# A change to a kernel

A Trainium2 kernel in raw Bass. Each change is traced through the code before it is run; then its result is given, and at the end why.

## The inputs

From the reference program:

~~~python
kernel_name = 'mk_gnn_resnorm_d4_gnn_r8_876eb9'
~~~

The reference program's inputs, by name, type and shape:

~~~text
x: float32 [12500, 64]
src: int32 [212500]
dst: int32 [212500]
edge_attr_3: float32 [212500, 3]
edge_attr_64: float32 [212500, 64]
edge_weight: float32 [212500]
edge_weight_n2: float32 [212500]
L0_gnn_W1: float32 [64, 64]
L0_gnn_b1: float32 [64]
L0_gnn_W2: float32 [64, 64]
L0_gnn_b2: float32 [64]
L1_gnn_W_fc: float32 [64, 64]
L1_gnn_W_fcr: float32 [64, 64]
L1_gnn_loop_W: float32 [64, 64]
L2_gnn_W: float32 [64, 64]
L2_gnn_b: float32 [64]
L2_gnn_deg_coeff: float32 [2]
L2_gnn_coeff_param: float32 [3]
L2_gnn_scale_param: float32 [1]
L3_gnn_Wd1: float32 [3, 64]
L3_gnn_bd1: float32 [64]
L3_gnn_g1: float32 [64]
L3_gnn_b1: float32 [64]
L3_gnn_Wd2: float32 [64, 64]
L3_gnn_bd2: float32 [64]
L3_gnn_g2: float32 [64]
L3_gnn_b2: float32 [64]
L3_gnn_W1: float32 [64, 64]
L3_gnn_W2: float32 [64, 64]
L3_gnn_W3: float32 [64, 64]
~~~

## The kernel

This version passes the check below. Parts that the changes do not touch are left out, as marked.

~~~python
import concourse.bass as bass
from concourse import mybir
from contextlib import ExitStack
F32 = mybir.dt.float32
I32 = mybir.dt.int32
BF16 = mybir.dt.bfloat16
U16 = mybir.dt.uint16
ALU = mybir.AluOpType
ACT = mybir.ActivationFunctionType
AX = mybir.AxisListType
P = 128
F = 64
# ... lines 13 to 17 left out
T = 64
TL = 26
NT = -(-E // (P * 2 * T)) * 2 * T
NCH = NT // T
EP = P * NT
# ... lines 23 to 29 left out
def gnn_resnorm(nc, x_in, src_0, dst_0, attr3_0, attr64_0, attr64T_0, w_0, w2_0, W, out):
    top = ExitStack()
    unique = [0]
    def alloc(ctx, name, shape, dt=F32):
        unique[0] += 1
        return ctx.enter_context(nc.sbuf_tensor(f"{name}_{unique[0]}", shape, dt))
# ... lines 36 to 39 left out
    def sem(name):
        unique[0] += 1
        phase_sems.append(nc.alloc_semaphore(name=f"{name}_{unique[0]}"))
# ... lines 43 to 80 left out
    keep = {o: keeps[:, n, :] for n, o in enumerate("ds")}
# ... lines 82 to 108 left out
    def constants():
# ... lines 110 to 118 left out
        with ExitStack() as c, nc.Block() as block:
            tp = ps(c, "wt_ps", [P, P])
            mean = alloc(c, "mean_d2", [P, 1])
# ... lines 122 to 264 left out
        def dve(self, dve, i, b):
            for k in range(T // KC):
                n = (i * 2 + b) * (T // KC) + k
                if not (isinstance(n, int) and n < 2):
                    dve.wait_ge(self.used, n - 1)
                for d, oh in self.oh[k % 2].items():
                    w = oh.shape[2]
                    v = self.dig[d][:, bass.ds(n * KC, KC)].unsqueeze(2).to_broadcast([P, KC, w])
                    u = self.iota[:, 0:w].unsqueeze(1).to_broadcast([P, KC, w])
                    t = dve.tensor_tensor(oh[:, :, :], v, u, ALU.is_equal)
                t.then_inc(self.ready, 1)
# ... lines 276 to 321 left out
        stored, back = sem("ptr_stored"), sem("ptr_back")
# ... lines 323 to 387 left out
    def sort_edges(first_row, key, second, third, fill=False):
# ... lines 389 to 397 left out
        with ExitStack() as c, nc.Block() as block:
# ... lines 399 to 403 left out
            if fill:
                rows_in = [sem(f"sort_rows{b}") for b in range(2)]
                tail_key, tail_end, tail_row, tail, filled, kept, fprep = (
# ... lines 407 to 422 left out
            idx = [alloc(c, f"sidx{b}", [P, T], I32) for b in range(2)]
# ... lines 424 to 433 left out
            def _(sp):
                def load(i, b):
# ... lines 436 to 440 left out
                    for h in range(2):
                        part = cols(spread, i * 2 + b)[:, h * T // 2:(h + 1) * T // 2, :]
                        sp.dma_start(part, zeros[:, :, :]).then_inc(zd, 16)
                def load_rows(i, b):
                    if not zero(i):
                        sp.wait_ge(moved[b], i * 16 * T)
                    sp.dma_start(recs[b][:, :, 0:F], cols(sums[0:EP, :], chunk(i * 2 + b))).then_inc(rows_in[b], 16)
# ... lines 448 to 464 left out
                sp.wait_ge(zd, 16 * (2 * NCH + 1))
            @block.gpsimd
            def _(pool):
# ... lines 468 to 474 left out
                if fill:
                    pool.iota(pos_i[:, :], pattern=[[1, NT]], base=0, channel_multiplier=NT).then_inc(fprep, 1)
                    pool.wait_ge(tail_key, 16)
                    pool.indirect_dma_start(elast[:, :], None, flat["end_d"].rearrange("(n a) -> n a", a=1),
                                            bass.IndirectOffsetOnAxis(ap=klast[:, 1:2], axis=0)).then_inc(tail_end, 16)
                    pool.wait_ge(tail_end, 16)
                    pool.indirect_dma_start(after[:, 0:F], None, sums,
                                            bass.IndirectOffsetOnAxis(ap=elast[:, 0:1], axis=0)).then_inc(tail_row, 16)
                def scatter(i, b):
# ... lines 484 to 486 left out
                    for j in range(T):
                        if j % (T // 4) == 0:
                            pool.wait_ge(idx_r, (i * 2 + b) * 4 + j // (T // 4) + 1)
                            pool.sem_inc(started, 1)
# ... lines 491 to 495 left out
                for b in range(2):
                    pool.wait_ge(moved[b], NCH // 2 * 16 * T)
            @block.scalar
            def _(act):
                def pack(i, b):
# ... lines 501 to 503 left out
                    for n in range(3):
# ... lines 505 to 507 left out
                        act.activation(d, s, ACT.Copy).then_inc(copied, 1)
                    act.wait_ge(copied, (i * 2 + b + 1) * 3)
                    act.sem_inc(packed, 1)
                def turned(ch, g, z):
# ... lines 512 to 514 left out
                    act.activation(ohT[z][:, :, :], pT[z][:, :, :], ACT.Copy).then_inc(tev, 1)
                def step(i, b):
                    ch = i * 2 + b
                    turned(ch, 0, 0)
                    for g in range(NGP):
                        if g + 1 < NGP:
                            turned(ch, g + 1, (g + 1) % 2)
                        for h in range(2):
                            act.wait_ge(placed, ch * NP2 + 2 * g + h + 2)
                            act.activation(place[:, :], pP[:, :], ACT.Copy).then_inc(pev, 1)
                        if g == (0 if zero(ch) else GF if fill else 3 * NGP // 4):
                            pack(i, b)
                act.wait_ge(placed, 1)
                act.activation(place[:, :], pP[:, :], ACT.Copy).then_inc(pev, 1)
                pairs(act, step)
            @block.vector
            def _(dve):
# ... lines 532 to 535 left out
                dve.sem_inc(const, 1)
# ... lines 537 to 567 left out
                def step(i, b, last=False):
# ... lines 569 to 572 left out
                    for g in range(NGP):
# ... lines 574 to 590 left out
                        if g % 4 == 3:
# ... lines 592 to 595 left out
                            dve.tensor_copy(idx[b][:, 16 * n:16 * n + 16], pos[:, 16 * n:16 * n + 16]).then_inc(idx_r, 1)
                    dve.wait_ge(idx_r, ch * 4 + 4)
                def fill_part(i, b, g):
                    ch = i * 2 + b
                    if g == GF:
                        dve.wait_ge(rows_in[b], i * 16 + 16)
                        dve.wait_ge(kept, ch + 1)
                        c0 = chunk(ch) * T
                        dve.tensor_copy(nxp[:, :], nx[:, bass.ds(c0, T)]).then_inc(fprep, 1)
                        dve.tensor_copy(ec[:, :], epos[:, bass.ds(c0, T)]).then_inc(fprep, 1)
# ... lines 606 to 611 left out
                    if g == FE - 1:
                        t.then_inc(tail, 1)
                        dve.wait_ge(tail, ch + 1)
                        dve.tensor_copy(after[:, :], recs[b][:, 0, 0:F + 1]).then_inc(kept, 1)
                        dve.sem_inc(filled, 1)
                if fill:
                    dve.wait_ge(fprep, 1)
                    dve.tensor_scalar(nx[:, :], share[:, :], 0.0, None, ALU.is_equal).then_inc(fprep, 1)
                    dve.scalar_tensor_tensor(epos[:, :], share[:, :], 0.0, pos_i[:, :], ALU.is_gt, ALU.mult).then_inc(fprep, 1)
# ... lines 621 to 669 left out
                def step(i, b):
                    ch = i * 2 + b
                    turn(ch, 0, b)
                    equal(ch, 0)
                    for g in range(NGP):
                        if g + 1 < NGP:
                            turn(ch, g + 1, b)
                        rows_of(ch, g, 0, b)
                        if g + 1 < NGP:
                            equal(ch, g + 1)
                        rows_of(ch, g, 1, b)
                pairs(pe, step)
    def edge_weights(c, block, free, src_c, dst_c, tiles):
# ... lines 683 to 686 left out
        def _(act):
            link = linker(act, "act")
            act.wait_ge(free, 1)
# ... lines 690 to 694 left out
            act.sem_inc(ax, 1)
# ... lines 696 to 699 left out
        def _(dve):
# ... lines 701 to 705 left out
            dve.sem_inc(ax, 1)
# ... lines 707 to 712 left out
            dve.sem_inc(pr, 1)
# ... lines 714 to 741 left out
    def masks(o, keys, c, block, pt, raw_in=None, src_c=None):
# ... lines 743 to 758 left out
        def _(dve):
# ... lines 760 to 762 left out
            kp = keep[o]
# ... lines 764 to 766 left out
            link(dve.tensor_reduce(out=m[:, :], in_=kp[:, :], op=ALU.min, axis=AX.X))
            link(dve.memset(ab[:, :], 0.0))
            link(dve.tensor_scalar(ab[:, :], ab[:, :], m[:, 0:1], None, ALU.add))
            dve.sem_inc(bc, 1)
# ... lines 771 to 777 left out
            link(dve.tensor_scalar(share[:, :], nx[:, :], -1.0, 1.0, ALU.mult, ALU.add))
            link(dve.tensor_tensor(share[:, :], share[:, :], cnt, ALU.mult))
            link(dve.tensor_scalar(nx[:, :], nx[:, :], NOROW, None, ALU.mult))
            link(dve.tensor_tensor(nx[:, :], nx[:, :], col[:, :], ALU.add))
            link(dve.tensor_reduce(out=m[:, :], in_=nx[:, :], op=ALU.min, axis=AX.X))
            link(dve.tensor_scalar(first_n[:, :], m[:, :], 1.0, None, ALU.add))
            link(dve.tensor_copy(rowf[:, :], rowb[:, :]))
            link(dve.tensor_tensor(m[:, :], m[:, :], rowf[:, :], ALU.add))
            link(dve.tensor_copy(end0[o][:, :], m[:, :]))
            dve.wait_ge(tr, 1)
            link(dve.tensor_copy(aT[o][:, :], pt))
            if src_c is not None:
                dve.sem_inc(done, 1)
                dve.wait_ge(raw_in, 32)
        @block.tensor
        def _(pe):
            pe.wait_ge(bc, 1)
            pe.transpose(pt, ab[:, :], ident[:, :]).then_inc(tr, 1)
        if src_c is not None:
            edge_weights(c, block, done, src_c[:, :], k[1][:, :], [k[0][:, :].bitcast(F32), nx[:, :],
                                                                  col[:, :].bitcast(F32), k[2][:, :].bitcast(F32)])
    def gathers(pool, table, idx, rows, idx_in, rows_in, free, go, w, n):
        def gather(i, b):
            if not isinstance(i, int) or i:
                free(pool, i, b)
            pool.wait_ge(idx_in[b], (i + 1) * 16)
            pool.sem_inc(go, 1)
            for j in range(w):
# ... lines 806 to 811 stand in the diff
        with eng.Fori(1, n // 2) as i:
            step(i, 0)
            step(i, 1)
    class Distances:
        def __init__(self, c, name, first, per, pa, gb, ss):
            S = lambda n: sem(f"dist_{name}_{n}")
            self.first, self.per = first * QUARTER, per
            self.a3_in, self.a3_T, self.a3_s, self.y1, self.y1_s = S("a3_in"), S("a3_T"), S("a3_s"), S("y1"), S("y1_s")
            self.sq, self.ln, self.ge, self.tr, self.ts, self.y2, self.y2_s = (S(n) for n in ("sq", "ln", "ge", "tr", "ts", "y2", "y2_s"))
            self.k, self.stored, self.var, self.sd = S("dve"), S("stored"), S("var"), S("sd")
            self.a3 = alloc(c, "a3", [P, P])
            self.a3T = alloc(c, "a3T", [F + 1, P])
            self.Y, self.SQ = alloc(c, "Y", [P, DW, F]), alloc(c, "SQ", [P, DW, F])
            self.yT = alloc(c, "yT", [P, 4, P])
            self.ss, self.gb, self.pa = ss, gb, pa
# ... lines 827 to 830 left out
        def start(self, dve):
            dve.memset(self.a3[:, :], 0.0).then_inc(self.k, 1)
            dve.memset(self.a3T[:, :], 1.0).then_inc(self.k, 1)
            for n, v in enumerate(("g1", "b1", "g2", "b2")):
                dve.tensor_copy(self.gb[:, n, :], dist_v[v][:, :]).then_inc(self.gb_in, 1)
            dve.wait_ge(self.gb_in, 4)
        def load(self, sp, i, b, k):
# ... lines 838 to 842 left out
            src = attr3_in.rearrange("(p t) f -> p (t f)", p=P)[:, bass.ds(ch * DW * 3 + self.first * 3, DW * 3)]
            sp.dma_start(self.a3[:, 0:DW * 3], src).then_inc(self.a3_in, 16)
        def store(self, sp, i, b, k):
            ch = (i * 2 + b) * self.per + k
            sp.wait_ge(self.ge, ch * 2 + 2)
            sp.dma_start(cols(dists, ch, DW, self.first), self.Y[:, :, :]).then_inc(self.stored, 16)
# ... lines 849 to 875 left out
        def act(self, act, i, b, k):
            self.act_first(act, i, b, k)
            self.act_second(act, i, b, k)
        def act_first(self, act, i, b, k):
            ch = (i * 2 + b) * self.per + k
            act.wait_ge(self.a3_T, ch + 1)
            act.activation(self.a3T[0:F, :], self.pa[0:F, :], ACT.Copy).then_inc(self.a3_s, 1)
# ... lines 883 to 886 left out
            act.activation(flat_(self.Y), flat_(self.p1), ACT.Copy).then_inc(self.y1_s, 1)
# ... lines 888 to 893 left out
            for g in range(2):
                act.wait_ge(self.tr, ch * 2 + g + 1)
                act.activation(self.yT[:, :, :], self.pt[:, :, :], ACT.Copy).then_inc(self.ts, 1)
                act.wait_ge(self.y2, ch * 2 + g + 1)
                act.activation(self.Y[:, 8 * g:8 * g + 8, :].rearrange("p a f -> p (a f)"),
                               self.p2[:, :, :].rearrange("p a f -> p (a f)"), ACT.Copy).then_inc(self.y2_s, 1)
# ... lines 900 to 907 left out
        def dve(self, dve, i, b, part, h):
            ch = (i * 2 + b) * self.per + part
            k = [ch * 12 + 6 * h + 2]
            def link(ins):
                ins.then_inc(self.k, 1)
                k[0] = k[0] + 1
                dve.wait_ge(self.k, k[0])
            Y, ss = self.Y, self.ss
            dve.wait_ge(self.sq, ch * 2 + h + 1)
            link(dve.reduce_sum(ss, self.SQ[:, :, :], axis=AX.X))
            link(dve.tensor_scalar(ss, ss, 1.0 / F, EPS, ALU.mult, ALU.add))
            dve.sem_inc(self.var, 1)
            dve.wait_ge(self.sd, ch * 2 + h + 1)
            link(dve.reciprocal(ss, ss))
            link(dve.tensor_tensor(Y[:, :, :], Y[:, :, :], ss.unsqueeze(2).to_broadcast([P, DW, F]), ALU.mult))
            for n, op in ((2 * h, ALU.mult), (2 * h + 1, ALU.add)):
                v = self.gb[:, n, :].unsqueeze(1).to_broadcast([P, DW, F])
                link(dve.tensor_tensor(Y[:, :, :], Y[:, :, :], v, op))
            dve.sem_inc(self.ln, 1)
# ... lines 927 to 940 left out
    def permute(name, table, to):
        w = table.shape[1]
        idx_in, rows_in, stored = ([sem(f"perm_{name}_{n}{b}") for b in range(2)] for n in ("idx", "rows", "out"))
        go = sem(f"perm_{name}_go")
        with ExitStack() as c, nc.Block() as block:
            idx = [alloc(c, f"idx{b}", [P, T], I32) for b in range(2)]
            rows = [alloc(c, f"rows{b}", [P, T, w]) for b in range(2)]
            @block.sync
            def _(sp):
                def step(i, b):
                    if not isinstance(i, int) or i:
                        sp.wait_ge(rows_in[b], i * 16 * T)
                    sp.dma_start(idx[b][:, :], cols(perm, i * 2 + b)).then_inc(idx_in[b], 16)
                    if not isinstance(i, int) or i or b:
                        store(*((i - 1, 1) if b == 0 else (i, 0)))
                def store(i, b):
                    sp.wait_ge(rows_in[b], (i + 1) * 16 * T)
                    sp.dma_start(cols(to, i * 2 + b), rows[b][:, :, :]).then_inc(stored[b], 16)
                pairs(sp, step)
                store(NCH // 2 - 1, 1)
                for b in range(2):
                    sp.wait_ge(stored[b], NCH // 2 * 16)
            @block.gpsimd
            def _(pool):
                gathers(pool, table, idx, rows, idx_in, rows_in, lambda e, i, b: e.wait_ge(stored[b], i * 16), go, T, NCH)
    @phase
    def turn_attr(table, to):
        W_ = TL // 2 * P
        side_in, stored = ([sem(f"turn_{n}{b}") for b in range(2)] for n in ("in", "out"))
        turned, copied = sem("turn_done"), sem("turn_copied")
        with ExitStack() as c, nc.Block() as block:
# ... lines 972 to 975 left out
            def _(sp):
                def store(ch, i, b):
                    sp.wait_ge(copied, ch + 1)
                    sp.dma_start(to[:, bass.ds(ch * W_, W_)], out_[b][:, :]).then_inc(stored[b], 16)
                def step(i, b):
                    ch = i * 2 + b
                    if not isinstance(i, int) or i:
                        sp.wait_ge(turned, ch - 1)
                    sp.dma_start(side[b][:, :, :], cols(table, ch, TL)).then_inc(side_in[b], 16)
                    if not isinstance(i, int) or i or b:
                        store(ch - 1, i, 1 - b)
# ... lines 987 to 992 left out
                def step(i, b):
                    pe.wait_ge(side_in[b], (i + 1) * 16)
                    if not isinstance(i, int) or i:
                        pe.wait_ge(copied, i * 2 + b - 1)
                    for h in range(TL // 2):
                        t = pe.transpose(pt[b][:, h, :], side[b][:, 2 * h:2 * h + 2, :].rearrange("p a f -> p (a f)"), ident[:, :])
                    t.then_inc(turned, 1)
                pairs(pe, step, NT // TL)
            @block.scalar
            def _(act):
                def step(i, b):
                    act.wait_ge(turned, i * 2 + b + 1)
                    if not isinstance(i, int) or i:
                        act.wait_ge(stored[b], i * 16)
                    act.activation(out_[b][:, :], pt[b][:, 0:TL // 2, :].rearrange("p h e -> p (h e)"), ACT.Copy).then_inc(copied, 1)
# ... lines 1008 to 1017 left out
        for name, table, to in (("w", w_0, w_in), ("w2", w2_0, w2_in)):
# ... lines 1019 to 1024 left out
    def sum_pass(name, o, idx_arr, table, to, last, first, per, mean=False, hist=None, beside=()):
        S = lambda n: [sem(f"{name}_{n}{b}") for b in range(2)]
        idx_in, rows_in, stored = S("idx"), S("rows"), S("stored")
        scanned, carried, go = sem(f"{name}_scanned"), sem(f"{name}_carried"), sem(f"{name}_go")
        shared, meant = sem(f"{name}_shared"), sem(f"{name}_meant")
        with ExitStack() as c, nc.Block() as block:
            idx = [alloc(c, f"idx{b}", [P, T], I32) for b in range(2)]
# ... lines 1032 to 1035 left out
            share_p = held[:, 896:896 + T].bitcast(F32)
            gb = gains[:, 0:2, :].rearrange("p a (b f) -> p (a b) f", f=F)
            dist = Distances(c, name, first, per, pa, gb, ss)
# ... lines 1039 to 1044 left out
            for part in beside:
                part(c, block, gains[0:F + 1, 3, :], cnt)
            @block.sync
            def _(sp):
                def load(i, b):
                    if not isinstance(i, int) or i:
                        sp.wait_ge(rows_in[b], i * 16 * T)
                    sp.dma_start(idx[b][:, :], cols(idx_arr, i * 2 + b)).then_inc(idx_in[b], 16)
                    if per == 1:
                        dist.load(sp, i, b, 0)
                def step(i, b):
                    load(i, b)
                    if not isinstance(i, int) or i or b:
                        bb, ii = (1, i - 1) if b == 0 else (0, i)
                        store(ii, bb)
                    if per == 2:
                        dist.load(sp, i, b, 0)
                def store(i, b):
                    if per == 2:
                        dist.load(sp, i, b, 1)
                        dist.store(sp, i, b, 0)
                    if mean:
                        sp.wait_ge(meant, i * 2 + b + 1)
                    else:
                        sp.wait_ge(scanned, i * 2 + b + 1)
                    sp.dma_start(cols(to[0:EP, :], i * 2 + b), rows[b][:, :, :]).then_inc(stored[b], 16)
                    dist.store(sp, i, b, per - 1)
                pairs(sp, step)
                store(NCH // 2 - 1, 1)
                for b in range(2):
                    sp.wait_ge(stored[b], NCH // 2 * 16)
                sp.wait_ge(dist.stored, NCH * per * 16)
            @block.gpsimd
            def _(pool):
                if cnt:
                    cnt.consts(pool)
                gathers(pool, table, idx, rows, idx_in, rows_in, lambda e, i, b: e.wait_ge(stored[b], i * 16), go, T, NCH)
            @block.tensor
            def _(pe):
                def step(i, b):
                    dist.pe_first(pe, i, b, 0)
                    if cnt:
                        cnt.pe(pe, i, b)
                    dist.pe_second(pe, i, b, 0)
                    if per == 2:
                        dist.pe_first(pe, i, b, 1)
                        dist.pe_second(pe, i, b, 1)
                if cnt:
                    cnt.pe_begin(pe)
                pairs(pe, step)
# ... lines 1095 to 1097 left out
            def _(act):
                def step(i, b):
                    for k in range(per):
                        dist.act(act, i, b, k)
                pairs(act, step)
            @block.vector
            def _(dve):
                dist.start(dve)
                dve.memset(last[:, :], 0.0).then_inc(carried, 1)
                def scan(i, b):
                    ch = i * 2 + b
                    dist.dve(dve, i, b, 0, 0)
                    if cnt:
                        cnt.dve(dve, i, b)
                    dve.wait_ge(rows_in[b], (i + 1) * 16 * T)
                    dve.wait_ge(carried, ch + 1)
                    k = keep_p[:, bass.ds(ch * T, T)]
# ... lines 1115 to 1117 left out
                    t.then_inc(scanned, 1)
                    dve.wait_ge(scanned, ch + 1)
                    dve.tensor_copy(last[:, 0:F], rows[b][:, T - 1, :]).then_inc(carried, 1)
                    if mean:
                        dve.tensor_copy(share_p, share[:, bass.ds(ch * T, T)]).then_inc(shared, 1)
                        dve.wait_ge(shared, ch + 1)
                        dve.wait_ge(carried, ch + 2)
                        w = share_p.unsqueeze(2).to_broadcast([P, T, F])
                        dve.tensor_tensor(rows[b][:, :, :], rows[b][:, :, :], w, ALU.mult).then_inc(meant, 1)
                    dist.dve(dve, i, b, 0, 1)
                    if per == 2:
                        dist.dve(dve, i, b, 1, 0)
                        dist.dve(dve, i, b, 1, 1)
                link = linker(dve, "dve")
                link(dve.tensor_copy(keep_b[:, :], keep[o][:, :]))
                link(dve.tensor_copy(held[:, 0:NT // 2], keep_b[:, :].bitcast(I32)))
                if cnt:
                    cnt.digits(dve, link)
                pairs(dve, scan)
                if cnt:
                    cnt.dve_end(dve, link)
                if mean:
                    dve.tensor_copy(last[:, F:F + 1], last_n[:, :]).then_inc(carried, 1)
    @phase
# ... lines 1142 to 1147 stand in the diff
        go, begun, masked, taken, scanned, carried, shared, out_made, stored = (q(n) for n in (
            "go", "begun", "masked", "taken", "scanned", "carried", "shared", "out_made", "stored"))
# ... lines 1150 to 1161 stand in the diff
                def step(i, b):
                    if not isinstance(i, int) or i:
                        sp.wait_ge(rows_in[b], i * 16 * T)
                    sp.dma_start(idx[b][:, :], cols(idx_arr, i * 2 + b)).then_inc(idx_in[b], 16)
                    dist.load(sp, i, b, 0)
                    if not isinstance(i, int) or i or b:
                        store(*((i - 1, 1) if b == 0 else (i, 0)))
                def store(i, b):
                    dist.store(sp, i, b, 0)
# ... lines 1171 to 1178 stand in the diff
                gathers(pool, table, idx, rows, idx_in, rows_in, lambda e, i, b: e.wait_ge(taken, i * 2 + b - 1), go, T, NCH)
            @block.tensor
            def _(pe):
                def step(i, b):
                    dist.pe_first(pe, i, b, 0)
                    dist.pe_second(pe, i, b, 0)
                pairs(pe, step)
            @block.scalar
            def _(act):
                def step(i, b):
                    ch = i * 2 + b
                    first = isinstance(i, int) and i == 0 and b == 0
                    dist.act(act, i, b, 0)
                    if first:
                        act.wait_ge(begun, 2)
                    else:
                        act.wait_ge(scanned, ch)
                    k = keep[o][:, bass.ds(ch * T, T)].unsqueeze(1).to_broadcast([P, FM, T])
                    act.activation(mask[:, :, 1:TB], k, ACT.Copy).then_inc(masked, 1)
                    act.wait_ge(rows_in[b], (i + 1) * 16 * T)
                    act.wait_ge(carried, ch + 1)
                    if not first:
                        act.wait_ge(out_made, ch)
                    act.activation(FB[:, :, 1:TB], rows[b].rearrange("p t f -> p f t"), ACT.Copy).then_inc(taken, 1)
                    if not mean:
                        if not first:
# ... lines 1205 to 1211 stand in the diff
                dve.memset(mask[:, :, 0:1], 0.0).then_inc(begun, 1)
                dve.memset(last[:, :], 0.0).then_inc(begun, 1)
                dve.memset(FB[:, :, 0], 0.0).then_inc(carried, 1)
                def step(i, b):
                    ch = i * 2 + b
                    first = isinstance(i, int) and i == 0 and b == 0
                    dist.dve(dve, i, b, 0, 0)
                    dist.dve(dve, i, b, 0, 1)
                    if mean:
                        dve.tensor_copy(share_p, share[:, bass.ds(ch * T, T)]).then_inc(shared, 1)
                    dve.wait_ge(masked, ch + 1)
                    dve.wait_ge(taken, ch + 1)
                    dve.wait_ge(carried, ch + 1)
                    for f0, f1 in thirds:
                        x = FB_flat[:, f0 * TB:f1 * TB]
                        t = dve.tensor_tensor_scan(x, mask_flat[:, 0:(f1 - f0) * TB], x, 0.0, ALU.mult, ALU.add)
                    t.then_inc(scanned, 1)
                    dve.wait_ge(scanned, ch + 1)
                    dve.tensor_copy(FB[:, :, 0], FB[:, :, T]).then_inc(carried, 1)
                    if mean:
                        if not first:
                            dve.wait_ge(stored, ch * 16)
# ... lines 1234 to 1243 stand in the diff
    @phase
    def moved_pass(last):
        NB, NM = 3, len(MOVED)
        at = [sum(MOVED[:n]) for n in range(NM)]
        rows_in = [sem(f"moved_rows{b}") for b in range(NB)]
        stored = [sem(f"moved_sums{b}") for b in range(NB)]
        taken, made, keeps_made, keyed, scanned, carried, col_out = (
            sem(f"moved_{n}") for n in ("taken", "consts", "keeps", "last_key", "scanned", "carried", "columns"))
        ends_in, ends_out, all_in, all_out = (sem(f"moved_{n}") for n in ("end_keys", "end_keys_out", "kept", "kept_T"))
        with ExitStack() as c, nc.Block() as block:
            rows = [alloc(c, f"rows{b}", [P, max(MOVED), RW]) for b in range(NB)]
            key0 = alloc(c, "key0", [P, 1], I32)
            held = {n: alloc(c, f"col_{n}", [P, NT], I32) for n in ("edge", "dst", "base")}
            col, till = alloc(c, "col", [P, NT], I32), alloc(c, "till", [P, NT])
# ... lines 1258 to 1261 left out
            kp = keep["s"]
            part = lambda a, n: a.rearrange("(p t) f -> p t f", p=P)[:, at[n]:at[n] + MOVED[n], :]
            @block.sync
            def _(sp):
                def load(n):
                    b = n % NB
                    if n >= NB:
                        sp.wait_ge(taken, 3 * (n - NB + 1))
                        sp.wait_ge(stored[b], n // NB * 16)
                    sp.dma_start(rows[b][:, 0:MOVED[n], :], part(moved_rows[0:EP, :], n)).then_inc(rows_in[b], 16)
                def store(n):
                    sp.wait_ge(carried, n + 2)
                    sp.dma_start(part(moved_rows[0:EP, :], n), rows[n % NB][:, 0:MOVED[n], :]).then_inc(stored[n % NB], 16)
                for n in range(NB):
                    load(n)
                for n in range(NM - 1):
                    store(n)
                    if n + NB < NM:
                        load(n + NB)
                sp.wait_ge(taken, 3 * NM)
# ... lines 1282 to 1285 left out
                store(NM - 1)
# ... lines 1287 to 1290 left out
            def _(pool):
# ... lines 1292 to 1295 left out
                for n, base in enumerate((1, -1)):
# ... lines 1297 to 1307 left out
            def _(act):
                for n in range(NM):
                    act.wait_ge(rows_in[n % NB], (n // NB + 1) * 16)
                    for k, name in enumerate(("edge", "dst", "base")):
                        d, s_ = held[name][:, at[n]:at[n] + MOVED[n]], rows[n % NB][:, 0:MOVED[n], (F, F + 2, F + 3)[k]]
# ... lines 1313 to 1316 left out
                        act.activation(d, s_, ACT.Copy).then_inc(taken, 1)
            @block.vector
            def _(dve):
# ... lines 1320 to 1322 left out
                for n in range(NM):
                    w, b = MOVED[n], n % NB
                    k, kc = rows[b][:, 0:w, F + 1].bitcast(I32), kp[:, at[n]:at[n] + w]
                    dve.wait_ge(rows_in[b], (n // NB + 1) * 16)
# ... lines 1327 to 1333 left out
                    if n == NM - 1:
# ... lines 1335 to 1338 left out
                        dve.sem_inc(ends_in, 1)
# ... lines 1340 to 1343 left out
                    t.then_inc(scanned, 1)
                    dve.wait_ge(scanned, n + 1)
# ... lines 1346 to 1349 left out
                link(dve.tensor_reduce(out=m[:, 0:1], in_=kp[:, 1:NT], op=ALU.min, axis=AX.X))
# ... lines 1351 to 1353 left out
                dve.sem_inc(all_in, 1)
# ... lines 1355 to 1363 left out
    TS = 26
    @phase
    def softmax_flat(name, idx_arr, table, side_arr, last, lastmax):
        NC = NT // TS
        W_ = 2 * F
        TB, HB, HF, SL = TS + 2, (TS + 2) * F // 2, F // 2, 4
        S = lambda n: [sem(f"{name}_{n}{b}") for b in range(2)]
        q = lambda n: sem(f"{name}_{n}")
        idx_in, rows_in = S("idx"), S("rows")
        go, side_in, formed, edged, seen, maxed, dk, valued, weighed, summed, carried = (q(n) for n in (
            "go", "side_in", "logits", "edge_columns", "running_maxima", "maxed", "steps", "valued", "weighed", "summed",
            "carried"))
        kills, act_step, expd, faded, copied, mstored, sstored, begun = (q(n) for n in (
            "kills", "act_step", "exponents", "faded", "by_edge", "mstored", "sstored", "begun"))
        with ExitStack() as c, nc.Block() as block:
            idx = [alloc(c, f"idx{b}", [P, TS], I32) for b in range(2)]
# ... lines 1380 to 1397 left out
            def _(sp):
# ... lines 1399 to 1403 left out
                def load_indices(i, b):
                    if not isinstance(i, int) or i:
                        sp.wait_ge(rows_in[b], i * 16 * TS)
                    sp.dma_start(idx[b][:, :], cols(idx_arr, i * 2 + b, TS)).then_inc(idx_in[b], 16)
                def step(i, b, last_step=False):
                    ch = i * 2 + b
                    load_side(i, b)
                    if not last_step:
                        load_indices(*((i, 1) if b == 0 else (i + 1, 0)))
                    if not isinstance(i, int) or i or b:
                        store(ch - 1)
                def store(ch):
                    sp.wait_ge(maxed, (ch + 1) * 2)
                    sp.dma_start(cols(maxes, ch, TS), M[:, :, :]).then_inc(mstored, 16)
                    sp.wait_ge(copied, (ch + 1) * 2)
                    sp.dma_start(cols(sums2[0:EP, :], ch, TS), DN[:, :, :]).then_inc(sstored, 16)
# ... lines 1420 to 1431 left out
            def _(pool):
                gathers(pool, table, idx, rows, idx_in, rows_in,
                        lambda e, i, b: e.wait_ge(valued, (i * 2 + b - 1) * 2), go, TS, NC)
            @block.scalar
            def _(act):
                def kill(ch):
                    k = neg[:, bass.ds(ch * TS, TS)].unsqueeze(1).to_broadcast([P, F, TS])
                    act.activation(kx[:, :, 1:TS + 1], k, ACT.Copy).then_inc(kills, 1)
                def fades(i, b, last_step=False):
# ... lines 1441 to 1454 left out
                    for s_ in range(2):
                        act.wait_ge(summed, ch * 2 + 2)
                        act.activation(DN[:, :, s_ * F:(s_ + 1) * F], by_edge(PV[:, s_, :, 1:TS + 1]), ACT.Copy).then_inc(copied, 1)
                act.wait_ge(begun, 4)
# ... lines 1459 to 1467 left out
            def _(dve):
                dve.memset(Hp[:, 0:1], -2 * BIG).then_inc(begun, 1)
                dve.memset(kx[:, :, 0:1], 0.0).then_inc(begun, 1)
                dve.memset(kx[:, :, TS + 1:TB], -2 * BIG).then_inc(begun, 1)
                dve.memset(PV[:, :, :, :], 0.0).then_inc(begun, 1)
                dve.memset(H_upto[:, :, TS], -BIG).then_inc(carried, 1)
                dve.wait_ge(begun, 4)
                def step(i, b):
# ... lines 1476 to 1485 left out
                    dve.wait_ge(rows_in[b], (i + 1) * 16 * TS)
# ... lines 1487 to 1529 left out
    def softmax_made(name, idx_arr, table, last, lastmax):
        NC = NT // TL
        TB, HB = TL + 2, (TL + 2) * F
        S = lambda n: [sem(f"{name}_{n}{b}") for b in range(2)]
        q = lambda n: sem(f"{name}_{n}")
        every_in, picked, rows_in, side_in = q("every_in"), q("picked"), S("rows"), S("side")
        go, formed, edged, seen, maxed, dk, valued, weighed, summed, carried = (q(n) for n in (
            "go", "logits", "edge_columns", "running_maxima", "maxed", "steps", "valued", "weighed", "summed", "carried"))
        kills, act_step, expd, faded, copied, mstored, sstored, begun = (q(n) for n in (
            "kills", "act_step", "exponents", "faded", "by_edge", "mstored", "sstored", "begun"))
        product, W2 = q("product"), TL // 2 * P
        with ExitStack() as c, nc.Block() as block:
            idx = [alloc(c, f"idx{b}", [P, TL], I32) for b in range(2)]
# ... lines 1543 to 1559 left out
            def _(sp):
                def load(i, b):
                    ch = i * 2 + b
                    def attr(array):
                        if not isinstance(i, int) or i:
                            sp.wait_ge(product, ch - 1)
                        sp.dma_start(attr_T[b].rearrange("p h e -> p (h e)"), array[:, bass.ds(ch * W2, W2)]).then_inc(side_in[b], 16)
# ... lines 1567 to 1571 left out
                def store(ch):
                    sp.wait_ge(maxed, ch + 1)
                    sp.dma_start(cols(maxes, ch, TL), M[:, :, :]).then_inc(mstored, 16)
                    sp.wait_ge(copied, (ch + 1) * 2)
                    sp.dma_start(cols(sums2[0:EP, :], ch, TL), DN[:, :, :]).then_inc(sstored, 16)
# ... lines 1577 to 1589 left out
            def _(pool):
                def gather(i, b):
# ... lines 1592 to 1601 left out
                def step(i, b):
                    pe.wait_ge(side_in[b], (i + 1) * 16)
                    if not isinstance(i, int) or i or b:
                        pe.wait_ge(formed, i * 2 + b)
                    for h in range(TL // 2):
                        t = pe.matmul(lg[:, h, :], attr_T[b][:, h, :], bd["fcr"][:, :], start=True, stop=True)
                    t.then_inc(product, 1)
# ... lines 1609 to 1634 left out
                def step(ch, b):
                    fades(ch, b)
                    kill(ch + 1)
                    back(ch)
# ... lines 1639 to 1703 left out
    def carry(name, o, src, last, lastmax, mean=False):
        FC = F + 1 if mean else F
        W_ = src.shape[1]
# ... lines 1707 to 1807 left out
    def node_phase(name, math, fetch=None, norm=False, weights=(), source=None, loop=None, vectors=(), stores=(),
# ... lines 1809 to 1811 left out
        used, vec_in, ready, turned, lhs, prod, evac, fin, stored = (q(n) for n in (
            "rows_used", "vectors", "ready", "turned", "lhs", "product", "product_out", "finished", "stored"))
# ... lines 1814 to 1818 left out
        with ExitStack() as c, nc.Block() as block:
            W_ = fetch[2] if fetch else 0
# ... lines 1821 to 1887 left out
            def _(dve):
# ... lines 1889 to 1905 left out
                for g in range(NG):
# ... lines 1907 to 1916 left out
                    if norm:
                        x = X[:, g * G:(g + 1) * G, :]
                        mean, v = small[0], small[1]
# ... lines 1920 to 2008 left out
    def similarity_pass(last):
        W_, TB, FM = F + 1, T + 1, 22
        runs = lambda w: [(f, min(f + FM, w)) for f in range(0, w, FM)]
        S = lambda n: [sem(f"L2_{n}{b}") for b in range(2)]
        q = lambda n: sem(f"L2_{n}")
        idx_in, rows_in, base_in_ = S("idx"), S("rows"), S("base")
        go, begun, own_in, taken, masked, filled, own_kept, steps, msg, scanned, carried, out_made, stored = (q(n) for n in (
            "go", "begun", "own_in", "taken", "masked", "filled", "own_kept", "steps", "msg", "scanned", "carried", "out_made",
            "stored"))
        with ExitStack() as c, nc.Block() as block:
            idx = [alloc(c, f"idx{b}", [P, T], I32) for b in range(2)]
# ... lines 2020 to 2023 left out
            UB, MB = alloc(c, "UB", [P, W_, TB]), alloc(c, "MB", [P, F, TB])
# ... lines 2025 to 2028 left out
            UB_flat, MB_flat, mask_flat = (t.rearrange("p f t -> p (f t)") for t in (UB, MB, mask))
            by_edge = lambda t: t.rearrange("p f t -> p t f")
            dist = Distances(c, "L2", 3, 1, pa, gains, ss)
            @block.sync
            def _(sp):
# ... lines 2034 to 2037 left out
                def step(i, b, last=False):
                    ch = i * 2 + b
                    if not isinstance(i, int) or i:
                        sp.wait_ge(msg, ch - 1)
                    if not last:
                        load_indices(*((i, 1) if b == 0 else (i + 1, 0)))
                    sp.dma_start(base[b][:, :], cols(sbase, ch)).then_inc(base_in_[b], 16)
                    if not isinstance(i, int) or i or b:
                        sp.wait_ge(taken, ch)
                    sp.dma_start(own[:, :, :], cols(spread, ch)).then_inc(own_in, 16)
                    dist.load(sp, i, b, 0)
                    if not isinstance(i, int) or i or b:
                        store(*((i - 1, 1) if b == 0 else (i, 0)))
                def store(i, b):
                    sp.wait_ge(out_made, i * 2 + b + 1)
                    sp.dma_start(cols(sums_s[0:EP, :], i * 2 + b), tmp[:, :, :]).then_inc(stored, 16)
                    dist.store(sp, i, b, 0)
# ... lines 2055 to 2070 left out
                def step(i, b):
                    dist.pe_first(pe, i, b, 0)
                    dist.pe_second(pe, i, b, 0)
# ... lines 2074 to 2092 left out
                def step(i, b, last=False):
                    ch = i * 2 + b
                    dist.act_first(act, i, b, 0)
                    if not last:
                        take(ch + 1)
                        flags(ch + 1)
                    back(ch)
                    dist.act_second(act, i, b, 0)
# ... lines 2101 to 2179 left out
    share = alloc(convs, "share", [P, NT])
    with ExitStack() as c:
        last = alloc(c, "last", [P, F + 1])
# ... lines 2183 to 2189 left out
        last = alloc(c, "last", [P, F])
# ... lines 2191 to 2200 left out
        last = alloc(c, "last", [P, F + 1])
# ... lines 2202 to 2220 left out
        last, lastmax = alloc(c1, "last", [P, 2 * F]), alloc(c1, "lastmax", [P, F])
# ... lines 2222 to 2257 left out
        last, lastmax = alloc(c, "last", [P, 2 * F]), alloc(c, "lastmax", [P, F])
# ... lines 2259 to 2298 left out
~~~

## The check

Each version is built for the chip and then run in the instruction-level simulator with its race detector on. The run must end, and the outputs must be finite and agree with the reference within bounds. A version can fail by a data race, a semaphore race, a deadlock, NaN or inf, wrong values, a read of memory that it has not written, or a refusal by the build. The simulator fills memory that was never written with NaN and refuses most reads of bytes that still belong to an earlier tile. The race detector takes semaphore waits and drains, with what follows from them, as order. Queue order serves between TensorE's matmuls and transposes, except in the row-tile case below; on another engine it does not order a compute instruction's write after an earlier compute instruction's read, whatever the distance. It also counts as data races, when nothing orders them, two engines on one PSUM bank and 32-partition quadrant, reads included; two matmuls from different row tiles of one tiling mode into one bank and quadrant; and two Pool instructions in which different Q7 cores both read or both write the same 16 partitions, the cores being counted from each operand's start partition. A wait on an engine's compute instruction covers its earlier compute instructions. Most reads of SBUF or PSUM bytes last written under another tensor's name are refused, padding included.

## Change 1, to the kernel above

~~~diff
--- before.py
+++ after.py
@@ -806,6 +806,13 @@
                 pool.indirect_dma_start(rows[b][:, j, :], None, table,
                                         bass.IndirectOffsetOnAxis(ap=idx[b][:, j:j + 1], axis=0)).then_inc(rows_in[b], 16)
         pairs(pool, gather, n)
+    def all_but_last(eng, step, n=NCH):
+        step(0, 0)
+        step(0, 1)
+        with eng.Fori(1, n // 2 - 1) as i:
+            step(i, 0)
+            step(i, 1)
+        step(n // 2 - 1, 0)
     def pairs(eng, step, n=NCH):
         step(0, 0)
         step(0, 1)
@@ -1142,6 +1149,7 @@
     def sum_flat(name, o, idx_arr, table, to, last, first, mean=False):
         TB, FM = T + 1, 22
         thirds = [(f, min(f + FM, F)) for f in range(0, F, FM)]
+        LC, LI, TAIL = NCH - 1, NCH // 2 - 1, ((0, 48), (48, T))
         S = lambda n: [sem(f"{name}_{n}{b}") for b in range(2)]
         q = lambda n: sem(f"{name}_{n}")
         idx_in, rows_in = S("idx"), S("rows")
@@ -1150,12 +1158,21 @@
         with ExitStack() as c, nc.Block() as block:
             idx = [alloc(c, f"idx{b}", [P, T], I32) for b in range(2)]
             rows = [alloc(c, f"rows{b}", [P, T, F]) for b in range(2)]
-            FB, OUT = alloc(c, "FB", [P, F, TB]), alloc(c, "OUT", [P, T, F])
+            FB_all, OUT = alloc(c, "FB", [P, F * (TB + 1)]), alloc(c, "OUT", [P, T, F])
+            FB = FB_all[:, 0:F * TB].rearrange("p (f t) -> p f t", t=TB)
             mask, pa, gains = ps(c, "mask", [P, FM, TB]), ps(c, "pa", [P, P]), ps(c, "gains", [P, 4, F])
             small = ps(c, "small", [P, DW + T])
             ss, share_p = small[:, 0:DW], small[:, DW:DW + T]
             FB_flat, mask_flat = FB.rearrange("p f t -> p (f t)"), mask.rearrange("p f t -> p (f t)")
             sums_by_edge = FB[:, :, 1:TB].rearrange("p f t -> p t f")
+            tails, tail_masks, at = [], [], 0
+            for c0, c1 in TAIL:
+                w = c1 - c0 + 1
+                tails.append(FB_all[:, at:at + F * w])
+                tail_masks.append(mask_flat[:, 0:FM * w])
+                at += F * w
+            tail_of = lambda n: tails[n].rearrange("p (f t) -> p f t", f=F)
+            tail_mask = lambda n: tail_masks[n].rearrange("p (f t) -> p f t", f=FM)
             dist = Distances(c, name, first, 1, pa, gains, ss)
             @block.sync
             def _(sp):
@@ -1171,8 +1188,12 @@
                     sp.wait_ge(out_made, i * 2 + b + 1)
                     sp.dma_start(cols(to[0:EP, :], i * 2 + b), OUT[:, :, :]).then_inc(stored, 16)
                 pairs(sp, step)
-                store(NCH // 2 - 1, 1)
-                sp.wait_ge(stored, NCH * 16)
+                dist.store(sp, LI, 1, 0)
+                for n, (c0, c1) in enumerate(TAIL):
+                    sp.wait_ge(out_made, LC + n + 1)
+                    part = to[0:EP, :].rearrange("(p t) f -> p t f", p=P)[:, LC * T + c0:LC * T + c1, :]
+                    sp.dma_start(part, OUT[:, c0:c1, :]).then_inc(stored, 16)
+                sp.wait_ge(stored, (LC + len(TAIL)) * 16)
                 sp.wait_ge(dist.stored, NCH * 16)
             @block.gpsimd
             def _(pool):
@@ -1205,7 +1226,26 @@
                             act.wait_ge(stored, ch * 16)
                         act.wait_ge(scanned, ch + 1)
                         act.activation(OUT[:, :, :], sums_by_edge, ACT.Copy).then_inc(out_made, 1)
-                pairs(act, step)
+                def closing():
+                    dist.act(act, LI, 1, 0)
+                    for n, (c0, c1) in enumerate(TAIL):
+                        w = c1 - c0
+                        act.wait_ge(begun, 3 + n)
+                        k = keep[o][:, LC * T + c0:LC * T + c1].unsqueeze(1).to_broadcast([P, FM, w])
+                        act.activation(tail_mask(n)[:, :, 1:w + 1], k, ACT.Copy).then_inc(masked, 1)
+                        act.wait_ge(rows_in[1], LI * 16 * T + 16 * c1)
+                        if n == 0:
+                            act.wait_ge(carried, LC + 2)
+                            act.wait_ge(out_made, LC)
+                        act.activation(tail_of(n)[:, :, 1:w + 1], rows[1][:, c0:c1, :].rearrange("p t f -> p f t"),
+                                       ACT.Copy).then_inc(taken, 1)
+                        if not mean:
+                            act.wait_ge(stored, LC * 16)
+                            act.wait_ge(scanned, LC + n + 1)
+                            act.activation(OUT[:, c0:c1, :], tail_of(n)[:, :, 1:w + 1].rearrange("p f t -> p t f"),
+                                           ACT.Copy).then_inc(out_made, 1)
+                all_but_last(act, step)
+                closing()
             @block.vector
             def _(dve):
                 dist.start(dve)
@@ -1234,10 +1274,39 @@
                         dve.wait_ge(shared, ch + 1)
                         w = share_p.unsqueeze(2).to_broadcast([P, T, F])
                         dve.tensor_tensor(OUT[:, :, :], sums_by_edge, w, ALU.mult).then_inc(out_made, 1)
-                pairs(dve, step)
-                dve.wait_ge(carried, NCH + 1)
-                dve.wait_ge(begun, 2)
-                dve.tensor_copy(last[:, 0:F], FB[:, :, T]).then_inc(carried, 1)
+                def closing():
+                    dist.dve(dve, LI, 1, 0, 0)
+                    dist.dve(dve, LI, 1, 0, 1)
+                    if mean:
+                        dve.tensor_copy(share_p, share[:, LC * T:LC * T + T]).then_inc(shared, 1)
+                    dve.wait_ge(begun, 2)
+                    dve.wait_ge(carried, LC + 1)
+                    dve.tensor_copy(last[:, 0:F], FB[:, :, 0]).then_inc(carried, 1)
+                    for n, (c0, c1) in enumerate(TAIL):
+                        w = c1 - c0
+                        dve.memset(tail_mask(n)[:, :, 0:1], 0.0).then_inc(begun, 1)
+                        dve.wait_ge(carried, LC + 2 * n + 2)
+                        if n == 0 and not mean:
+                            dve.wait_ge(out_made, LC)
+                        dve.tensor_copy(tail_of(n)[:, :, 0], last[:, 0:F]).then_inc(carried, 1)
+                        dve.wait_ge(masked, LC + n + 1)
+                        dve.wait_ge(taken, LC + n + 1)
+                        dve.wait_ge(carried, LC + 2 * n + 3)
+                        for f0, f1 in thirds:
+                            x = tails[n][:, f0 * (w + 1):f1 * (w + 1)]
+                            t = dve.tensor_tensor_scan(x, tail_masks[n][:, 0:(f1 - f0) * (w + 1)], x, 0.0, ALU.mult, ALU.add)
+                        t.then_inc(scanned, 1)
+                        dve.wait_ge(scanned, LC + n + 1)
+                        dve.tensor_copy(last[:, 0:F], tail_of(n)[:, :, w]).then_inc(carried, 1)
+                        if mean:
+                            dve.wait_ge(stored, LC * 16)
+                            dve.wait_ge(shared, NCH)
+                            wt = share_p[:, c0:c1].unsqueeze(2).to_broadcast([P, w, F])
+                            dve.tensor_tensor(OUT[:, c0:c1, :], tail_of(n)[:, :, 1:w + 1].rearrange("p f t -> p t f"), wt,
+                                              ALU.mult).then_inc(out_made, 1)
+                all_but_last(dve, step)
+                closing()
+                dve.wait_ge(carried, LC + 2 + 2 * len(TAIL))
                 if mean:
                     dve.tensor_copy(last[:, F:F + 1], last_n[:, :]).then_inc(carried, 1)
     MOVED = (64,) + (P,) * 12 + (64,)
~~~

### Trace

1. The hunks, in order.
- `all_but_last`: new loop driver; runs chunks 0 to NCH-2.
- `sum_flat` header: LC = NCH-1, LI = NCH//2-1, TAIL = ((0,48),(48,64)).
- Allocation: `FB` becomes a view of `FB_all` [P, 64*66]. `tails` are SBUF views of it; `tail_masks` are views of the PSUM `mask`.
- SP: the last store is split in two; `out_made`, `stored`, `dist.stored` are touched.
- ACT: `closing` with `begun`, `masked`, `rows_in[1]`, `carried`, `out_made`, `taken`, `stored`, `scanned`.
- DVE: `closing` with `begun`, `carried`, `masked`, `taken`, `scanned`, `shared`, `stored`, `out_made`; `last` is now written several times.

2. Loop driver. It issues steps (0,0), (0,1), then i = 1..NCH//2-2 with both b, then (NCH//2-1, 0). The last is chunk NCH-2 = LC-1. Chunk LC goes to `closing` on ACT and DVE. SP, PE and Pool still run `pairs` over all NCH chunks, and `closing` calls `dist.act(act, LI, 1, 0)` and both halves of `dist.dve`, so the distance counts match.

3. Shapes. Tail 0 has w = 49 and takes columns 0:3136. Tail 1 has w = 17 and takes 3136:4224. `FB_all` has 64*66 = 4224 columns, so both fit and are disjoint. The masks need 22*49 = 1078 and 22*17 = 374 elements of 22*65 = 1430. The last third has f0:f1 = 44:64, 20 rows, within 22. The added SBUF is 256 bytes per partition; the total cannot be formed from the printed lines. DVE and ACT write fp32 in PSUM, and each scan has one PSUM input (`mask`) beside SBUF views, which is legal.

4. `carried` on DVE. The initial memset gives 1 and LC steps give LC+1. `dve.wait_ge(carried, LC + 1)` holds before `last <- FB[:, :, 0]`, which gives LC+2. For n=0: wait LC+2, column copy gives LC+3, wait LC+3, scan, copy to `last` gives LC+4. For n=1: wait LC+4, then LC+5, wait LC+5, then LC+6. The final wait is LC+2+4 = LC+6. Every write of `last` follows a wait covering its previous read, and `begun >= 2` covers its initial memset. The counts agree.

5. Does tail 0 overwrite `FB` while it is still being read? ACT waits `carried, LC + 2` (column 0 read done) and `out_made, LC` (chunk LC-1 sums read). On DVE, the non-mean branch waits `out_made, LC`. In the mean branch the reader is DVE's own `tensor_tensor` of chunk LC-1. Later `link` waits in `dist.dve`, and `wait_ge(carried, LC + 2)` on a still later DVE instruction, cover it. The overlap closes.

6. Mask reuse. For n=0, DVE memsets the stride-49 column after having waited on `scanned` LC and `masked` LC, so the old scan and ACT's old fill are done. ACT waits `begun` 3 before filling columns 1..48. For n=1, DVE has waited `scanned` LC+1 and `masked` LC+1 before its memset, and ACT waits `begun` 4. The fill and memset therefore never overlap in time in the mask banks. The scan waits `masked`, which follows `begun`, so the zero column is also ordered before the scan. Whether another PSUM tensor shares the mask's third bank depends on `ps`, whose lines are left out.

7. Output path, non-mean. `stored` reaches LC*16 from chunks 0..LC-1; SP issues chunk LC-1's store in step (LI,1). ACT waits that total and then `scanned` LC+1, writes OUT[:, 0:48], and `out_made` becomes LC+1. SP issues part 0 only then. At n=1 the wait `stored, LC*16` has already been passed by ACT, so part 0's increments do not decide it. OUT[:, 48:64] is disjoint from part 0's source. The final wait (LC+2)*16 needs every increment.

8. Output path, mean. `shared` reaches NCH with chunk LC, and DVE waits for it before reading `share_p`. The write of `share_p` follows the link waits of `dist.dve`, which cover the earlier read. `stored` and `out_made` behave as in step 7. No engine waits in a circle: DVE n=0 needs ACT's fills, which need `begun` 3 and `carried` LC+2, both given before DVE waits. DVE n=1 needs `masked` and `taken` LC+2, and ACT gets there after `begun` 4 and, for non-mean, `scanned` LC+1.

9. Can ACT know that the first 48 gathered rows have landed? The gather issues, for j in 0..63,
`pool.indirect_dma_start(rows[b][:, j, :], ...).then_inc(rows_in[b], 16)`,
with no wait between the DMAs. Up to 64 are in flight on one semaphore. The old wait, `(i + 1) * 16 * T`, needs all increments issued so far: for chunk LC, LI*1024 + 1024. The new one at n=0 is
`act.wait_ge(rows_in[1], LI * 16 * T + 16 * c1)`,
which is LI*1024 + 768 while gathers 48..63 may also be incrementing.

10. Is there an order that makes the first 768 increments belong to j = 0..47? The Trainium skill's "DMA: Bandwidth & Descriptors" page says each DMA's 16 comes as +1s from engines that finish independently, that nothing orders DMAs across the 16 engines, and that with two DMAs in flight on one semaphore a later one's early completions can fill an earlier one's count. With 64 in flight, 15 engines could run ahead into j = 48 and later while one lags at j = 40, and the sum still reaches 768. Issue order on the Pool queue does not repair this.

11. Is anything else holding ACT back until j = 47 lands? Its other waits before the read `rows[1][:, c0:c1, :]` are `begun`, `carried`, `out_made` and its own distance waits. None follows chunk LC's gathers. SP's `rows_in[1]` wait for this buffer covers only LI*1024, the previous use. So the wait can be met by increments of different DMAs, and the read of columns 0:48 has no sound producer edge. At n=1, c1 = 64 gives the full total, which closes the second part.

12. Ranking. The space, counts, mask reuse and OUT splitting hold on the printed lines. The fault is the partial `rows_in[1]` wait at n=0, present in every call of `sum_flat` whatever `mean` is. It is a wait that different increments can meet, so a semaphore race is the expected first report. The same missing edge could instead be named as a data race on `rows[1]`. A pass remains possible if the detector takes each gather's increment as arriving in issue order.

Verdict before the run: it fails with a semaphore race (chance of passing: 27 in 100).

### Result

The version failed with a semaphore race.

~~~text
SemaphoreRace: Activation (I-23954) waits for semaphore $103 conv1d_rows1_550 >= 13056, which can be met by Pool (I-23382) (incremented it to 12304), Pool (I-23385) (incremented it to 12320), Pool (I-23388) (incremented it to 12336), Pool (I-23391) (incremented it to 12352), Pool (I-23394) (incremented it to 12368), Pool (I-23397) (incremented it to 12384), Pool (I-23400) (incremented it to 12400), Pool (I-23403) (incremented it to 12416), Pool (I-23406) (incremented it to 12432), Pool (I-23409) (incremented it to 12448), Pool (I-23412) (incremented it to 12464), Pool (I-23415) (incremented it to 12480), Pool (I-23418) (incremented it to 12496), Pool (I-23421) (incremented it to 12512), Pool (I-23424) (incremented it to 12528), Pool (I-23427) (incremented it to 12544), Pool (I-23430) (incremented it to 12560), Pool (I-23433) (incremented it to 12576), Pool (I-23436) (incremented it to 12
~~~

## Trying a fix

Steps 9 to 11 found it: Activation waits for `conv1d_rows1_550` >= 13056, which is 12 * 1024 + 768, while all 64 gathers increment `rows_in[1]`. The cut message lists Pool increments from 12304 on. The last 16 gathers need their own semaphore, leaving the first 48 rows an exact total.

~~~diff
--- before.py
+++ after.py
@@ -797,6 +797,6 @@
             edge_weights(c, block, done, src_c[:, :], k[1][:, :], [k[0][:, :].bitcast(F32), nx[:, :],
                                                                   col[:, :].bitcast(F32), k[2][:, :].bitcast(F32)])
-    def gathers(pool, table, idx, rows, idx_in, rows_in, free, go, w, n):
-        def gather(i, b):
+    def gathers(pool, table, idx, rows, idx_in, rows_in, free, go, w, n, late=None):
+        def gather(i, b, final=False):
             if not isinstance(i, int) or i:
                 free(pool, i, b)
@@ -805,6 +805,11 @@
             for j in range(w):
                 pool.indirect_dma_start(rows[b][:, j, :], None, table,
-                                        bass.IndirectOffsetOnAxis(ap=idx[b][:, j:j + 1], axis=0)).then_inc(rows_in[b], 16)
-        pairs(pool, gather, n)
+                                        bass.IndirectOffsetOnAxis(ap=idx[b][:, j:j + 1], axis=0)).then_inc(
+                                            late[1] if final and j >= late[0] else rows_in[b], 16)
+        if late is None:
+            pairs(pool, gather, n)
+        else:
+            all_but_last(pool, gather, n)
+            gather(n // 2 - 1, 1, True)
     def all_but_last(eng, step, n=NCH):
         step(0, 0)
@@ -1151,4 +1156,5 @@
         thirds = [(f, min(f + FM, F)) for f in range(0, F, FM)]
         LC, LI, TAIL = NCH - 1, NCH // 2 - 1, ((0, 48), (48, T))
+        rows_late = sem(f"{name}_rows_late")
         S = lambda n: [sem(f"{name}_{n}{b}") for b in range(2)]
         q = lambda n: sem(f"{name}_{n}")
@@ -1198,5 +1204,6 @@
             @block.gpsimd
             def _(pool):
-                gathers(pool, table, idx, rows, idx_in, rows_in, lambda e, i, b: e.wait_ge(taken, i * 2 + b - 1), go, T, NCH)
+                gathers(pool, table, idx, rows, idx_in, rows_in, lambda e, i, b: e.wait_ge(taken, i * 2 + b - 1), go, T, NCH,
+                        late=(TAIL[0][1], rows_late))
             @block.tensor
             def _(pe):
@@ -1234,6 +1241,8 @@
                         k = keep[o][:, LC * T + c0:LC * T + c1].unsqueeze(1).to_broadcast([P, FM, w])
                         act.activation(tail_mask(n)[:, :, 1:w + 1], k, ACT.Copy).then_inc(masked, 1)
-                        act.wait_ge(rows_in[1], LI * 16 * T + 16 * c1)
+                        if n == 1:
+                            act.wait_ge(rows_late, 16 * (c1 - c0))
                         if n == 0:
+                            act.wait_ge(rows_in[1], LI * 16 * T + 16 * c1)
                             act.wait_ge(carried, LC + 2)
                             act.wait_ge(out_made, LC)
~~~

The first wait, at 13056, now needs every increment that `rows_in[1]` ever gets, and `rows_late` reaches exactly 256 for the last 16 rows. SP's wait before reusing `idx[1]` counts earlier chunks only, so it is unaffected. Each `sum_flat` call takes one more semaphore and Pool issues its last two chunks outside the loop. The main risks are the left-out last line of `sem` and a fault in the tail that the first message hid; the printed counts argue for a pass. Chance of passing: 84 in 100.

The patched version passed the check.

The run confirms the patch under the check; the patched version was not run on a chip. It cures the fault: each of Activation's two waits asks for the full total of what can be in flight on its semaphore. Nothing of the change is given up, since the first 48 columns can still be taken while the last 16 gathers run. It costs one semaphore per `sum_flat` call. The tries guessed at no left-out line except the last line of `sem`, which the forecast named as a risk. The printed code shows no other place to mend.

## Why change 1 failed

The deciding rule is in the Trainium skill's "DMA: Bandwidth & Descriptors" page: the engines of a DMA finish independently, nothing orders DMAs across them, and a shared semaphore can reach a partial count early. Before the change, the wait `(i + 1) * 16 * T` protected these lines, because it asked for every increment issued so far on `rows_in[b]`.

The result on a chip could be wrong: the skill page reports stale reads observed on trn2 in one test program under this arithmetic, and ACT could copy stale rows into the tail. This kernel was not run on a chip.

The trace in hindsight. The verdict before the run was right. Steps 9, 10 and 11 decide the case, and they hold.

Steps 3 and 6 left the SBUF total and the `ps` bank layout open, because those lines are left out. The patched version keeps that allocation, the split masks and the `carried`, `begun` and `out_made` counts, and it passed, which settles those doubts for the check. No second fault was named.

To carry over. When a change splits one chunk of gathers into parts, check that each wait asks for the full total of everything that may be in flight on its semaphore. A wait for the first 48 of 64 unordered DMAs does not name which 48 have landed; each part needs its own semaphore, or the later DMAs must be ordered after the wait or after the increments that it counts.
